# A change to a kernel

A Trainium2 kernel in raw Bass. Each change is traced through the code before it is run; then its result is given, and at the end why.

## The inputs

The reference program's inputs, by name, type and shape:

~~~text
x: float32 [2, 1024, 640]
ctx_768: float32 [2, 2048, 384]
L0_xattn_Wq: float32 [640, 640]
L0_xattn_Wk: float32 [384, 640]
L0_xattn_Wv: float32 [384, 640]
L0_xattn_Wq_ca: float32 [4, 640]
L0_xattn_Wk_ca: float32 [384, 640]
L0_xattn_Wv_ca: float32 [384, 640]
L0_xattn_Wout: float32 [640, 640]
L0_xattn_b_out: float32 [640]
~~~

## The kernel

This version passes the check below. Parts that the changes do not touch are left out, as marked.

~~~python
from contextlib import ExitStack
from dataclasses import dataclass
from typing import Callable
import concourse.bass as bass
from concourse import mybir
import numpy as np
F32 = mybir.dt.float32
F32R = mybir.dt.float32r
ALU = mybir.AluOpType
ACT = mybir.ActivationFunctionType
AX = mybir.AxisListType.X
P = 128
B, SQ, HID = 2, 1024, 640
SKV, CD, NT = 2048, 384, 4
SK = SKV - NT
NH = 8
D = HID // NH
SCALE = float(D) ** -0.5
MC, KC = HID // P, CD // P
HT = NH * NT
CH = 512
HALF = HID // 2
KT = SKV // P
LASTK = SK - (KT - 1) * P
ST = SQ // P
G = B * NH
DA = D + 1
LO_A = P - D
LO_B = D - LO_A
SHIFT = D + LO_B
RING = 5
MAX_FROM = 6
PB = 4
PF = 3
NA = 3
MXN = ST * SKV // CH
STEPS = MXN + 1
PHASE = 512
# ... lines 39 to 44 stand in the diff
GROUPS_AT = {("q", 1): (0, 1, 2, 3, 4), ("k", 2): (0, 2, 4), ("v", 2): (1, 4, 7), ("k", 3): (1,)}
def gather_index():
    return np.linspace(0, CD - 1, SQ).astype(np.int64)
def token_row(h):
    return 32 * (h % 4) + 16 * (h // 4)
def quarter(h):
    return slice(32 * (h % 4), 32 * (h % 4 + 1))
def products(a, b):
    return ((a[0], b[0]), (a[0], b[1]), (a[1], b[0]))
@dataclass
class Stage:
    sync: Callable
    gpsimd: Callable
    scalar: Callable
    vector: Callable
    tensor: Callable
class Scope:
    def __init__(self, nc, stack, sems):
# ... lines 63 to 77 left out
    def sem(self, name):
        return self.sems.enter_context(self.nc.semaphore(name))
class Heads:
    def __init__(self, s, spare, spare2, b1, eye, mrow):
        sb, sem = s.sb, s.sem
# ... lines 83 to 97 left out
        self.o_raw = [spare2[0:DA, 0:SQ], spare[0:DA, 0:SQ]]
# ... lines 99 to 101 left out
        self.o_act = sem("at_o_act")
# ... lines 103 to 178 left out
        at = mx_ps[n % 2]
        dve.wait_ge(self.mx_full, n + 1)
        if k < MXN:
            qt, c = divmod(k, SKV // CH)
            w = min(CH, SK - c * CH)
            dve.tensor_reduce(self.mpart[:, g % 2, qt, c:c + 1], at[:, 0:w], AX, ALU.max).then_inc(self.mx_done, 1)
        else:
            dve.tensor_copy(self.mrow[:, g % 2, :], at[0:ST, 0:P]).then_inc(self.mx_done, 1)
    def top(self, dve, g):
        p = g % 2
        dve.wait_ge(self.mx_done, g * STEPS + MXN)
        dve.tensor_reduce(self.mtop[:, p, :], self.mpart[:, p], AX, ALU.max).then_inc(self.mtop_done, 1)
        dve.wait_ge(self.mtop_done, g + 1)
        dve.tensor_scalar(self.mneg[:, p, :], self.mtop[:, p, :], -1.0, None, ALU.mult).then_inc(self.neg_done, 1)
        dve.wait_ge(self.neg_done, g + 1)
    def invert(self, dve, g):
        p = g % 2
        dve.wait_ge(self.den_in[p], (g // 2 + 1) * 16)
# ... lines 197 to 203 stand in the diff
        eng.dma_start(scratch["rden"][g:g + 1, :].rearrange("o (p j) -> p (o j)", p=P),
                      self.rden[p][:]).then_inc(self.rden_out, 16)
        eng.wait_ge(self.rden_out, (g + 1) * 16)
        if g:
            eng.wait_ge(self.norm_done, g)
        eng.dma_start(self.rbc[:, None, :], scratch["rden"][None, g:g + 1, :].to_broadcast([D, 1, SQ])
                      ).then_inc(self.rbc_in, 16)
    def normalise(self, pool, g):
        p = g % 2
        pool.wait_ge(self.rbc_in, (g + 1) * 16)
        pool.tensor_tensor(self.o_raw[p][0:D, :], self.o_raw[p][0:D, :], self.rbc[:], ALU.mult
                           ).then_inc(self.norm_done, 1)
        pool.wait_ge(self.norm_done, g + 1)
    def put(self, eng, scratch, g):
        p = g % 2
        eng.wait_ge(self.norm_done, g + 1)
        eng.dma_start(scratch["hs"][g * D:(g + 1) * D, :], self.o_raw[p][0:D, :]).then_inc(self.hs_out[p], 16)
def project(nc, outer, kept, w, d, scratch):
    NS = SKV // CH
    NQ = SQ // CH
    with ExitStack() as stack:
        s = Scope(nc, stack, outer.sems)
        ctx_f = [s.sb(f"ctx_f{i}", [P, 1, KC, CH]) for i in range(2)]
        ctx_s = [(s.sb(f"ctx_hi{i}", [P, KC, CH], F32R), s.sb(f"ctx_lo{i}", [P, KC, CH], F32R)) for i in range(2)]
        x_f = kept["x_f"]
        ca_f = kept["ca_f"]
        ca_raw, ca, ca1, marks = kept["ca_raw"], kept["ca"], kept["ca1"], kept["marks"]
        part = s.sb("pj_part", [P, NH * KC, 2])
        top = s.sb("pj_top", [P, NH * KC])
        x_s = (kept["x_hi"], kept["x_lo"])
        ring, v_t = w["ring"], w["v_t"]
        v_pair = [v_t[:, i].bitcast(F32R) for i in range(2)]
        banks = [s.psum(f"bank{i}", [P, CH]) for i in range(8)]
        u_all = kept["u"]
        ctx_in = [s.sem(f"pj_ctx_in{i}") for i in range(2)]
        ctx_hi, ctx_lo = s.sem("pj_ctx_hi"), s.sem("pj_ctx_lo")
        x_in, x_hi, x_lo = s.sem("pj_x_in"), s.sem("pj_x_hi"), s.sem("pj_x_lo")
        full, hi_done, done = s.sem("pj_full"), s.sem("pj_hi"), s.sem("pj_done")
        ring_out = [outer.sem(f"pj_ring_out{i}") for i in range(RING)]
        v_out = [outer.sem(f"pj_v_out{i}") for i in range(2)]
        w_in = [s.sem(f"pj_w_in{n}") for n in range(4)]
# ... lines 245 to 250 stand in the diff
        ca1_done = s.sem("pj_ca1")
        top_done, marks_in = s.sem("pj_top_done"), s.sem("pj_marks_in")
        flat = v_t[:].rearrange("p i a h t d -> p (i a h t d)")
        v_ones = s.sem("pj_v_ones")
        n_k = KC * HID
        stages = [("wk", flat[:, 0:n_k]), ("wv", flat[:, n_k:2 * n_k]),
                  ("wqca", flat[:, 2 * n_k:2 * n_k + MC * P]), ("wq", ca_f[:])]
        stages = [(n, v.rearrange("p (m n) -> p m n", m=w[n][0].shape[1])) for n, v in stages]
        jobs = []
        maxima = [(top, kc, u) for u in range(2) for top in range(NH // 4) for kc in range(KC)]
        def with_maxima(some, c):
            for i, job in enumerate(some):
                jobs.append(job)
                if i in GROUPS_AT.get((job[0], c), ()):
                    top, kc, u = maxima.pop(0)
                    jobs.extend(("m", u, (4 * top + r, kc, u)) for r in range(4))
        for c in range(NS):
            with_maxima([("k", c, m) for m in range(MC)], c)
# ... lines 269 to 287 left out
        def gpsimd(pool):
            pool.sem_inc(ctx_lo, 3)
            pool.sem_inc(x_lo, 1)
            for b in range(B):
                for c in range(NS):
                    if b == 0 and c == 1:
                        pool.wait_ge(w_in[3], 16)
                    if b == 0 and c == 2:
                        pool.wait_ge(ctx0_lo, KC)
                    pool.wait_ge(ctx_lo, b * NS + c + 1)
                    if b or c:
                        pool.dma_start(ctx_f[c % 2][:], ctxT[:, b:b + 1, :, c * CH:(c + 1) * CH]
                                       ).then_inc(ctx_in[c % 2], 16)
                    if c < NQ and (b or c):
                        q = c
                        if b == 0:
                            pool.wait_ge(full, last["v", 0] + 1 + NJ)
                        pool.wait_ge(x_lo, b * NQ + q + 1)
                        pool.dma_start(x_f[:], xT[:, bass.ds(b, 1), :, q * CH:(q + 1) * CH]
                                       ).then_inc(x_in, 16)
                    if b == 0 and c == 0:
                        pool.wait_ge(wk_lo, KC)
                        pool.wait_ge(w_lo, 2)
                        pool.memset(v_t[:, 0, :, :, :, D:DA], 1.0).then_inc(v_ones, 1)
                        pool.wait_ge(v_ones, 1)
                        pool.memset(v_t[:, 1, :, :, :, D:DA], 0.0).then_inc(v_ones, 1)
                    if b == 0 and c == 1:
                        pool.wait_ge(w_lo, 3)
                        pool.dma_start(ca_raw[:].rearrange("p (b n) -> p b n", b=B),
                                       d["ca_rows"].rearrange("b k n -> k b n")).then_inc(ca_in, 16)
            pool.wait_ge(ca1_done, NH)
            pool.wait_ge(top_done, 2 * B)
            shift_tokens(pool, kept, ca1, B - 1)
        def sync(sp):
            for k in range(KC):
                sp.dma_start(stages[0][1][:, k, :], d["wk"][k * P:(k + 1) * P, :]).then_inc(wk_in[k], 16)
            for n, (name, stage) in list(enumerate(stages))[1:]:
                sp.dma_start(stage, d[name].rearrange("(m p) n -> p m n", p=P)).then_inc(w_in[n], 16)
                if name == "wqca":
                    sp.dma_start(marks[:], d["marks"]).then_inc(marks_in, 16)
                    sp.dma_start(x_f[:], xT[:, 0:1, :, 0:CH]).then_inc(x0_in, 16)
            for b in range(B):
                nr = ns = 0
                for n, (kind, c, m) in enumerate(jobs):
# ... lines 332 to 342 left out
                    if kind in "kq":
# ... lines 344 to 347 left out
                        at = (bass.ds(b * HID + m * P, P), slice(c * CH, (c + 1) * CH))
                        sp.wait_ge(hi_done, b * NSP + ns + 1)
                        sp.dma_start(to[0][at], hi[:].bitcast(F32)).then_inc(ring_out[nr % RING], 16)
                        sp.wait_ge(done, b * NJ + n + 1 + 8)
# ... lines 352 to 355 left out
                    if kind == "v" and m[0] == CH // P - 1:
# ... lines 357 to 359 left out
                        sp.wait_ge(done, b * NJ + n + 1 + 8)
# ... lines 361 to 365 left out
        def scalar(act):
            for k in range(KC):
                act.dma_start(ctx_f[0][:, :, k, :], ctxT[:, 0:1, k, 0:CH]).then_inc(ctx0_in[k], 16)
            for i in range(RING):
                act.sem_inc(ring_out[i], 32)
            def split_ctx(b, c):
                act.wait_ge(ctx_in[c % 2], (b * (NS // 2) + c // 2 + c % 2) * 16)
                act.wait_ge(full, b * NJ + read_ctx(c - 2))
                act.activation(ctx_s[c % 2][0][:], ctx_f[c % 2][:, 0], ACT.Copy).then_inc(ctx_hi, 1)
            def split_x(b, q):
                if b or q:
                    act.wait_ge(x_in, (b * NQ + q) * 16)
                else:
                    act.wait_ge(x0_in, 16)
                act.wait_ge(full, b * NJ + read_x(q - 1))
                act.activation(x_s[0][:], x_f[:, 0], ACT.Copy).then_inc(x_hi, 1)
            def split_ca():
                act.wait_ge(ca_in, 16)
                act.activation(ca[:], ca_raw[:], ACT.Identity, scale=marks[:, 3:4]).then_inc(ca_hi, 1)
            def spread_ca(h):
                if h == 0:
                    act.wait_ge(ca_lo, 1)
                spread_tokens(act, kept, ca1, B - 1, h).then_inc(ca1_done, 1)
# ... lines 389 to 396 stand in the diff
                act.activation(w[name][0][:], stage, ACT.Copy).then_inc(w_hi, 1)
            split_w(1)
            split_w(2)
            split_x(0, 0)
            for b in range(B):
                nr = 0
                for n, (kind, c, m) in enumerate(jobs):
                    if kind == "k" and m == 0 and c < NS - 1 and (b or c):
                        split_ctx(b, c + 1)
                    if (b, kind, c, m) == (0, "q", 0, 0):
                        split_ctx(0, 1)
                    if (b, kind, c, m) == (0, "v", 0, (0, 0)):
                        split_w(3)
                    if kind == "k" and m == 0 and c == NS - 1 and b < B - 1:
                        split_ctx(b + 1, 0)
                    if kind == "v" and m == (0, 0) and c == NS - 1 and b < B - 1:
                        split_x(b + 1, 0)
                    if kind == "k" and m == 0 and c == 1:
# ... lines 415 to 422 left out
                    if kind == "v":
                        t, u = m
                        if b == 0 and c == 0 and t == 0 and u == 0:
                            act.wait_ge(wk_lo, KC)
                            act.wait_ge(w_lo, 2)
                        if t == 0 and (b or c):
                            act.wait_ge(v_out[u], (b * NS + c) * 32)
                        act.activation(v_pair[0][:, u, :, t, 0:D],
                                       banks[n % 8][:, 0:HALF].rearrange("p (h d) -> p h d", d=D), ACT.Copy
                                       ).then_inc(hi_done, 1)
                    elif kind == "u":
                        if b == 0 and c == 0:
                            act.wait_ge(marks_in, 16)
                        dst = u_all[:, bass.ds(b * SQ + c * CH, CH)]
                        act.activation(dst, banks[n % 8][:], ACT.Identity, bias=marks[:, 2:3], scale=marks[:, 0:1]
                                       ).then_inc(hi_done, 1)
                    else:
                        act.wait_ge(ring_out[nr % RING], (b * (NR // RING) + nr // RING + 1) * 32)
                        act.activation(ring[nr % RING][0][:], banks[n % 8][:], ACT.Copy).then_inc(hi_done, 1)
# ... lines 442 to 447 stand in the diff
            def split_x(b, q):
                dve.wait_ge(x_hi, b * NQ + q + 1)
                hi, lo = x_s
                dve.tensor_tensor(lo[:], x_f[:, 0], hi[:].bitcast(F32), ALU.subtract).then_inc(x_lo, 1)
            def split_ca():
                dve.wait_ge(ca_hi, 1)
                dve.scalar_tensor_tensor(out=ca[:], in0=ca_raw[:], scalar=marks[:, 4:5],
                                         in1=ca[:].bitcast(F32), op0=ALU.mult, op1=ALU.add).then_inc(ca_lo, 1)
            def negate_top(b):
                dve.wait_ge(done, b * NJ + last_m + 1 + 8)
                dve.tensor_reduce(top[:], part[:], AX, ALU.max).then_inc(top_done, 1)
# ... lines 459 to 465 stand in the diff
                                  ALU.subtract).then_inc(ctx0_lo, 1)
                hi, lo = w["wk"]
                dve.wait_ge(wk_hi, k + 1)
                dve.tensor_tensor(lo[:, k, :], stages[0][1][:, k, :], hi[:, k, :].bitcast(F32),
                                  ALU.subtract).then_inc(wk_lo, 1)
            def split_w(n):
                name, stage = stages[n]
                dve.wait_ge(w_hi, n)
                dve.tensor_tensor(w[name][1][:], stage, w[name][0][:].bitcast(F32),
                                  ALU.subtract).then_inc(w_lo, 1)
            split_w(1)
            split_w(2)
            split_x(0, 0)
            for b in range(B):
                nr = ns = 0
                for n, (kind, c, m) in enumerate(jobs):
                    if kind == "k" and m == 0 and c < NS - 1 and (b or c):
                        split_ctx(b, c + 1)
# ... lines 484 to 495 left out
                    bank = banks[n % 8]
                    if kind == "m":
                        h, kc, u = m
                        dve.wait_ge(full, b * NJ + n + 1 + NJ)
                        dve.tensor_reduce(part[:, h * KC + kc, u:u + 1], bank[:], AX, ALU.max).then_inc(done, 1)
                        if n == last_m:
                            negate_top(b)
                        continue
                    dve.wait_ge(hi_done, b * NSP + ns + 1)
                    if kind == "v":
                        t, u = m
                        at = (slice(None), u, slice(None), t, slice(0, D))
                        dve.tensor_tensor(v_pair[1][at], bank[:, 0:HALF].rearrange("p (h d) -> p h d", d=D),
                                          v_pair[0][at].bitcast(F32), ALU.subtract).then_inc(done, 1)
                    elif kind == "u":
                        if b == 0 and c == 0:
                            dve.wait_ge(marks_in, 16)
                        dst = u_all[:, bass.ds(b * SQ + c * CH, CH)]
                        dve.scalar_tensor_tensor(out=dst, in0=bank[:], scalar=marks[:, 1:2], in1=dst.bitcast(F32),
                                                 op0=ALU.mult, op1=ALU.add).then_inc(done, 1)
                    else:
                        hi, lo = ring[nr % RING]
                        dve.tensor_tensor(lo[:], bank[:], hi[:].bitcast(F32), ALU.subtract).then_inc(done, 1)
# ... lines 519 to 525 stand in the diff
                            pe.wait_ge(ctx0_hi, k + 1)
                            pe.wait_ge(wk_hi, k + 1)
                        elif i == 1:
# ... lines 529 to 539 stand in the diff
                for n, (kind, c, m) in enumerate(jobs):
                    bank = banks[n % 8]
                    if b == 0 and kind == "k" and c == 0:
                        if m == 0:
                            first_keys()
                        continue
                    if b == 0 and c == 0 and m in (0, (0, 0)) and kind != "m":
                        pe.wait_ge(w_lo, {"v": 1, "q": 3, "u": 3}[kind])
                    if kind == "k" and m == 0:
                        pe.wait_ge(ctx_lo, b * NS + c + 1 + 2)
                    if kind == "q" and m == 0:
                        pe.wait_ge(x_lo, b * NQ + c + 1 + 1)
                    pe.wait_ge(done, b * NJ + n + 1)
                    if kind == "m":
                        h, kc, u = m
                        if (h, kc) == (0, 0):
                            pe.wait_ge(ca_lo, 1)
                            pe.wait_ge(done, b * NJ + last["u", u] + 1 + 8)
# ... lines 558 to 563 left out
                    mm = None
                    for k in range(nk):
                        if kind == "k":
                            pairs = [(a[:, k, m * P:(m + 1) * P], y[:, k, :])
                                     for a, y in products(w["wk"], ctx_s[c % 2])]
                            to = bank[:]
                        elif kind == "v":
                            t, u = m
                            pairs = [(a[:, k, t * P:(t + 1) * P], y[:, k, u * HALF:(u + 1) * HALF])
                                     for a, y in products(ctx_s[c % 2], w["wv"])]
                            to = bank[:, 0:HALF]
# ... lines 575 to 580 left out
                        for i, (a, y) in enumerate(pairs):
                            mm = pe.matmul(to, a, y, start=k == 0 and i == 0, stop=k == nk - 1 and i == 2)
                    mm.then_inc(full, 1)
        def written(eng):
            eng.wait_ge(full, (B + 1) * NJ)
            for i in range(RING):
                eng.wait_ge(ring_out[i], 32 + B * NR // RING * 32)
            for i in range(2):
                eng.wait_ge(v_out[i], B * NS * 32)
        def evicted(pe, left):
            pe.wait_ge(done, B * NJ + 8 - left)
        return Stage(sync, gpsimd, scalar, vector, tensor), written, evicted
def spread_tokens(act, kept, to, b, h):
    at = (b * 2 + h // 4) * CD
    return act.activation(to[:, h * CD:(h + 1) * CD], kept["ca"][:, at:at + CD].bitcast(F32), ACT.Copy,
                          scale=kept["marks"][:, 5 + h % 4:6 + h % 4])
def shift_tokens(eng, kept, ca, b):
    for h in range(NH):
        r = token_row(h) + 3 * NT
        row = ca[r:r + 1, h * CD:(h + 1) * CD].rearrange("o (p c) -> o p c", c=KC)
        eng.dma_start(row.bitcast(F32), kept["ntop"][:, b, h * KC:(h + 1) * KC].bitcast(F32)
                      ).then_inc(kept["ntop_in"][b][h], 16)
def tokens(nc, outer, kept, at, written, evicted, d, scratch):
    with ExitStack() as stack:
# ... lines 605 to 646 left out
        for c in range(KC):
            q = np.flatnonzero(idx // P == c)
            lo, hi = int(q[0]), int(q[-1]) + 1
            cuts = [lo, CH, hi] if lo < CH < hi else [lo, hi]
            spans += [(c, a, z) for a, z in zip(cuts, cuts[1:])]
        order = (1, 0)
        heads = [(b, h) for b in order for h in range(NH)]
        rows = lambda a: a.rearrange("(m p) n -> p m n", p=P)
# ... lines 655 to 659 left out
        def sync(sp):
# ... lines 661 to 668 left out
            sp.dma_start(wout[:], rows(d["wout"])).then_inc(wout_in, 16)
# ... lines 670 to 693 left out
        def scalar(act):
            def raw_out(n):
# ... lines 696 to 698 left out
                act.activation(raw[n % 2][:], acc_ps[n % 2], ACT.Copy).then_inc(raw_done, 1)
# ... lines 700 to 703 left out
            def vw_out(u):
                act.wait_ge(vw_full, u + 1)
                for b in range(B):
                    act.activation(kept["vw"][:, b, u * HALF:(u + 1) * HALF], f_ps[u][:, 0:HALF], ACT.Copy
                                   ).then_inc(vw_hi, 1)
            def first_copy():
                b = order[0]
                act.wait_ge(g_full, 1)
                act.activation(kept["p2g"][:, b, :], s_ps[b][:].rearrange("p u n -> p (u n)"), ACT.Copy
# ... lines 713 to 732 left out
        def last_copy(act):
            b = order[-1]
            act.wait_ge(g_full, B)
            act.activation(kept["p2g"][:, b, :], s_ps[b][:].rearrange("p u n -> p (u n)"), ACT.Copy
                           ).then_inc(g_done, 1)
        def vector(dve):
# ... lines 739 to 743 left out
            def fold(n):
# ... lines 745 to 747 left out
                for c in range(KC):
# ... lines 749 to 751 left out
                    else:
                        chained(dve.scalar_tensor_tensor(out=s2[:, b, c, :], in0=t_ps[n % 2][:, c, 0:HT], scalar=r,
                                                         in1=s2[:, b, c, :], op0=ALU.mult, op1=ALU.add))
# ... lines 755 to 759 left out
            def weigh(i, b):
                v = s2[:, b].rearrange("p c (h t) -> p (c h) t", t=NT)
                dve.wait_ge(e2_done, i + 1)
                chained(dve.tensor_reduce(t2[:, b, :], v, AX, ALU.add))
# ... lines 764 to 770 left out
            def low_vw(u):
                cols = slice(u * HALF, (u + 1) * HALF)
                dve.wait_ge(vw_hi, B * (u + 1))
                for b in range(B):
                    own, low = slice(b * HT, (b + 1) * HT), slice((b + 1) * HT, (b + 2) * HT)
                    dve.tensor_tensor(kept["vw"][low, b, cols], f_ps[u][own, 0:HALF],
                                      kept["vw"][own, b, cols].bitcast(F32), ALU.subtract).then_inc(vw_done, 1)
# ... lines 778 to 812 left out
        def tensor(pe):
            def fold_tokens(group):
# ... lines 815 to 818 left out
                for c in range(KC):
                    mm = pe.matmul(f_ps[i][:, m * B * NT:(m + 1) * B * NT], wt[:, c, m * P:(m + 1) * P],
                                   caT[:, c, :], start=c == 0, stop=c == KC - 1)
                if m == MC - 1:
                    mm.then_inc(tok_full, 1)
            def fold_keys():
                pe.wait_ge(wqT_in, 16)
                pe.wait_ge(bd_done, 3 * B)
                for h in range(NH):
                    for m in range(MC):
                        mm = pe.matmul(f_ps[0][0:D, h * B * HT:(h + 1) * B * HT], wqT[:, m, h * D:(h + 1) * D],
                                       bd[0][:, m].rearrange("p b h t -> p (b h t)"),
                                       start=m == 0, stop=m == MC - 1)
                mm.then_inc(wk2_full, 1)
            def fold_values(u):
                pe.wait_ge(wout_in, 16)
                pe.wait_ge(bd_done, 3 * B)
                for m in range(MC):
                    own = bd[1][:, m].rearrange("p r b h t -> p (r b h t)")
                    mm = pe.matmul(f_ps[u][:, 0:HALF], own, wout[:, m, u * HALF:(u + 1) * HALF],
                                   start=m == 0, stop=m == MC - 1)
                mm.then_inc(vw_full, 1)
            def first_gather():
# ... lines 842 to 845 left out
                for c, a, z in spans:
                    mm = pe.matmul(s_ps[b][:, a // CH, a % CH:a % CH + z - a],
                                   p2[:, b, c].rearrange("p r h t -> p (r h t)"),
                                   onehot[:, a:z], start=True, stop=True)
                mm.then_inc(g_full, 1)
            def scores(k):
# ... lines 852 to 859 left out
                for t in range(2):
                    st = 2 * j + t
                    mm = pe.matmul(s_ps[k % 2][:, t, 0:CD],
                                   kept["u"][:, b * SQ + st * P:b * SQ + (st + 1) * P],
                                   ca[b][:, h * CD:(h + 1) * CD], start=True, stop=True)
                mm.then_inc(s_full, 1)
            def token_scores(n):
# ... lines 867 to 870 left out
                for c in range(KC):
                    mm = pe.matmul(t_ps[n % 2][:, c, :], raw[n % 2][:, c * P:(c + 1) * P],
                                   kept["wk2"][:, b, h, :], start=True, stop=True)
                mm.then_inc(t_full, 1)
            total = len(heads) * pairs
            scores(0)
            for k in range(total):
# ... lines 878 to 889 left out
                for t in range(2):
                    mm = pe.matmul(acc_ps[n % 2], xn[b][:, 2 * j + t, h, :], p1[k % 3][:, t, :],
                                   start=j == 0 and t == 0, stop=j == pairs - 1 and t == 1)
                mm.then_inc(pv_done, 1)
# ... lines 894 to 909 left out
        def last_gather(pe):
# ... lines 911 to 913 left out
            for c, a, z in spans:
                mm = pe.matmul(s_ps[b][:, a // CH, a % CH:a % CH + z - a],
                               p2[:, b, c].rearrange("p r h t -> p (r h t)"),
                               onehot[:, a:z], start=True, stop=True)
            mm.then_inc(g_full, 1)
        def folded_values(pe):
            pe.wait_ge(vw_done, 2 * B)
        def gathered(eng, n):
            eng.wait_ge(g_done, n)
        return Stage(sync, gpsimd, scalar, vector, tensor), (folded_values, gathered, last_gather, last_copy)
def pieces(n):
# ... lines 925 to 928 left out
    rows = [None, (g, MXN)] if t == 0 and g < G else []
    return rows + ([(g + 1, each * t + k) for k in range(each)] if g + 1 < G else [])
def attend(nc, outer, kept, at, wout, tokens_end, d, scratch):
    assert sum(FIRST_PIECES) == MXN and len(FIRST_PIECES) == KT - EARLY
    folded_values, gathered, last_gather, last_copy = tokens_end
    with ExitStack() as stack:
        s = Scope(nc, stack, outer.sems)
        at.second(s)
        v_s, o_raw = at.v_s, at.o_raw
# ... lines 938 to 942 left out
        at.prob_hi = prob_hi
# ... lines 944 to 947 left out
        o_ps = wide[3][0:DA].rearrange("p u n -> p (u n)")
        at.wide = wide
# ... lines 950 to 952 left out
        N = G * KT
        keys = lambda n: P if n % KT < KT - 1 else LASTK
        on_pool = [n % KT in POOL_T and n < N - KT for n in range(N)]
        def wait_low(eng, n):
            if on_pool[n]:
                eng.wait_ge(pl_pool, on_pool[:n + 1].count(True))
            else:
                eng.wait_ge(pl_dve, on_pool[:n + 1].count(False))
        def make_low(eng, n, sem):
            r = keys(n)
            eng.wait_ge(e_done, n + 1)
            eng.tensor_tensor(pl[n % PB][0:r, :], prob[n % PF][0:r, :], ph[n % PB][0:r, :].bitcast(F32),
                              ALU.subtract).then_inc(sem, 1)
        def sync(sp, prefetch):
# ... lines 967 to 973 left out
            for g in range(1, G):
                sp.wait_ge(s_full, g * KT)
                if g + 2 < G:
                    at.load_a(sp, scratch, g + 2)
                else:
                    prefetch(sp, g + 2 - G)
                if g + 1 < G:
                    at.load_b(sp, scratch, g + 1)
                at.spread(sp, scratch, g - 1)
                if g + 1 < G:
# ... lines 984 to 986 left out
                if g + 1 < G:
                    at.shift(sp, g + 1)
        def gpsimd(pool):
            def split_wout(k):
# ... lines 991 to 996 left out
                else:
                    pool.wait_ge(wout_in, 16)
                    pool.tensor_tensor(hi[:, m, :], wout_f[:, m, :], at.one[:].to_broadcast([P, HID]),
# ... lines 1000 to 1008 left out
                    split_wout(g - 1)
                if t == 11 and g:
                    at.normalise(pool, g - 1)
            pool.wait_ge(wout_lo, MC)
        def scalar(act):
            def exp(n, between=lambda: None):
                r = keys(n)
                act.wait_ge(s_full, n + 1)
                if n >= PB:
                    act.wait_ge(pv_done, n + 1 - PB)
                act.activation(ph[n % PB][0:r, :], s_ps[n % 2][0:r, :], ACT.Exp, scale=SCALE
                               ).then_inc(ph_done, 1)
                between()
                if n >= PF:
                    wait_low(act, n - PF)
                act.activation(prob[n % PF][0:r, :], s_ps[n % 2][0:r, :], ACT.Exp, scale=SCALE
                               ).then_inc(e_done, 1)
            def take(g):
# ... lines 1027 to 1033 stand in the diff
            for n in range(N):
                g, t = divmod(n, KT)
                between = (lambda: take(g)) if t == KT - 1 else (lambda: None)
                if n + 2 < N:
                    exp(n + 2, between)
                else:
                    between()
        def vector(dve, early_split):
            def split(n):
                if n < N and not on_pool[n]:
                    make_low(dve, n, pl_dve)
            split(0)
            for n in range(N):
                g, t = divmod(n, KT)
                todo = [piece for piece in pieces(n) if piece]
                first = SPLIT_AT if todo and todo[0][1] < MXN else 0
                for h, k in todo[:first]:
                    at.max_piece(dve, mx_ps, h, k)
# ... lines 1052 to 1058 left out
                if g == G - 1:
                    early_split(dve, t)
        def tensor(pe):
            def scores(n, between):
                g, t = divmod(n, KT)
                r = keys(n)
                if t == 0:
                    at.a_loaded(pe, g)
                    pe.wait_ge(at.qkb_in[g % 2], (g // 2 + 1) * 64)
                    pe.wait_ge(at.neg_in[g % 2], (g // 2 + 1) * 16)
                if n >= 2:
                    pe.wait_ge(e_done, n - 1)
                for a, y, first in ((at.keys_a(g), at.queries_a(g), True), (at.keys_b(g), at.queries_b(g), False)):
                    rows = P if first else SHIFT + 1
                    for u in range(2):
                        mm = pe.matmul(s_ps[n % 2][0:r, u * CH:(u + 1) * CH], a[0:rows, t * P:t * P + r],
                                       y[0:rows, u * CH:(u + 1) * CH], start=first, stop=not first)
                    if first:
                        between()
                mm.then_inc(s_full, 1)
            def values(n, between):
                g, t = divmod(n, KT)
# ... lines 1081 to 1094 stand in the diff
                    if m < 2:
                        between()
                mm.then_inc(pv_done, 1)
            pe.wait_ge(at.kb_ones, 1)
            gathered(pe, 1)
            scores(0, lambda: None)
            last_gather(pe)
            folded_values(pe)
            scores(1, lambda: None)
            for n in range(N):
                todo = pieces(n)
                def between():
                    piece = todo.pop(0) if todo else None
                    if piece:
                        at.score_piece(pe, mx_ps, *piece)
                if n == 0:
                    values(n, lambda: None)
                    gathered(pe, B)
                if n + 2 < N:
                    scores(n + 2, between)
                if n:
                    values(n, between)
                while todo:
                    between()
        return Stage(sync, gpsimd, scalar, vector, tensor)
def output(nc, outer, kept, at, wout, d, scratch, out):
    with ExitStack() as stack:
        s = Scope(nc, stack, outer.sems)
        bias = kept["u_flat"][:, 0:HID]
        x_t = [kept["u_flat"][:, (1 + i) * HID:(2 + i) * HID] for i in range(2)]
        o_t = [a[:, 0:HID] for a in kept["probs"]]
        NO, NU, TU, NT_OUT = len(o_t), B * SQ // CH, CH // P, B * ST
        unit = lambda a: a[:, 0:MC * CH].rearrange("p (m n) -> p m n", m=MC)
        values = lambda p: at.v_s[p][:].rearrange("p i t d -> p (i t d)")
        whole = [unit(a) for a in (at.a[1], at.b[0], at.a[0], values(1))]
        high = [unit(a) for a in (at.a[2], values(0), at.b[1], at.prob_hi[:].rearrange("p i n -> p (i n)"))]
# ... lines 1131 to 1142 stand in the diff
        def load_x(eng, n):
            b, t = divmod(n, ST)
            eng.dma_start(x_t[n % 2], d["x"][b, t * P:(t + 1) * P, :]).then_inc(x_in[n % 2], 16)
        def prefetch(sp, i):
            if i == 0:
                for p in range(2):
                    sp.wait_ge(at.hs_out[p], 16 * NH // 2)
            load_unit(sp, i)
            if i == 0:
                sp.dma_start(bias, d["bias"].to_broadcast([P, HID])).then_inc(bias_in, 16)
                for n in range(2):
                    load_x(sp, n)
        def high_part(dve, i, m):
            if m == 0:
                dve.wait_ge(hs_in[i], 16)
            dve.tensor_copy(high[i][:, m], whole[i][:, m].bitcast(F32)).then_inc(hi[i], 1)
        def low_part(dve, i, m):
            dve.wait_ge(hi[i], m + 1)
            dve.tensor_tensor(whole[i][:, m], whole[i][:, m].bitcast(F32), high[i][:, m].bitcast(F32),
                              ALU.subtract).then_inc(lo[i], 1)
        def early_split(dve, t):
            first = KT - 2 * MC
            if t == first:
                dve.wait_ge(at.s_full, (G - 1) * KT)
            if t == first + MC:
                dve.wait_ge(at.pv_done, (G - 1) * KT)
            if t >= first:
                i, m = divmod(t - first, MC)
                high_part(dve, i, m)
                low_part(dve, i, m)
        def sync(sp):
            at.spread(sp, scratch, G - 1)
            at.put(sp, scratch, G - 1)
            for p in range(2):
                sp.wait_ge(at.hs_out[p], 16 * G // 2)
            sp.wait_ge(at.s_full, N)
# ... lines 1179 to 1184 stand in the diff
                pool.tensor_tensor(x_t[n % 2], x_t[n % 2], bias, ALU.add).then_inc(xb, 1)
            pool.wait_ge(bias_in, 16)
            pool.wait_ge(lo[1], MC)
            for n in range(2):
                add_bias(n)
            at.normalise(pool, G - 1)
            for n in range(2, NT_OUT):
                add_bias(n)
# ... lines 1193 to 1199 stand in the diff
                i = {TU: 2, TU + 2: 3}.get(n)
                if i:
                    act.wait_ge(hs_in[i], 16)
# ... lines 1203 to 1213 stand in the diff
                dve.wait_ge(full, n + 1)
                dve.wait_ge(xb, n + 1)
                if n >= NO:
                    dve.wait_ge(o_out[n % NO], 16 * (n // NO))
                u = lambda a: a.rearrange("p (u n) -> p u n", u=2)
                ps = at.wide[SLOTS[n % 4]]
# ... lines 1220 to 1229 stand in the diff
                    for m in range(MC):
                        low_part(dve, i, m)
        def tensor(pe):
            for n in range(NT_OUT):
                i, t = divmod(n, TU)
                b, q = divmod(n, ST)
                ps = at.wide[SLOTS[n % 4]]
                if n == 0:
                    pe.wait_ge(at.mx_done, G * STEPS)
# ... lines 1239 to 1260 stand in the diff
    dram = lambda name, shape: nc.dram_tensor(name, shape, F32, kind="Internal").ap()
    scratch = {
        "kh": dram("k_hi_d", [B * HID, SKV]), "kl": dram("k_lo_d", [B * HID, SKV]),
        "qh": dram("q_hi_d", [B * HID, SQ]), "ql": dram("q_lo_d", [B * HID, SQ]),
        "vh": dram("v_hi_d", [G, P, KT * DA]), "vl": dram("v_lo_d", [G, P, KT * DA]), "hs": dram("heads_d", [B * HID, SQ]), "rden": dram("rden_d", [G, SQ]),
    }
    with ExitStack() as stack:
        s = Scope(nc, stack, stack)
        marks, ntop = s.sb("marks", [P, 9]), s.sb("ntop", [P, B, NH * KC], F32R)
        s.align("first_pad")
        u = s.place_before("u", [P, B * SQ], F32R)
        u_flat = s.sb("u_place", [P, B * SQ])
        ca_raw, ca = s.place_row(("ca_raw", [P, B * 2 * CD], F32), ("ca", [P, B * 2 * CD], F32R))
        ca_f = s.sb("ca_f", [P, MC * HID])
        n_x, n_k, n_p = ST * NH * DA, KC * HID, 2 * CD
        n_c, n_m = KC * B * NT, MC * NH
        _, eye = s.place_row(("x_f_used", [P, n_k + n_c + n_m + CD], F32), ("eye", [P, P], F32R))
        x_f = s.sb("x_f", [P, 1, MC, CH])
        kept = {
            "u": u, "u_flat": u_flat, "ca_f": ca_f, "ca_raw": ca_raw, "ca": ca,
            "marks": marks, "ntop": ntop,
            "ca_in": s.sem("ca_in"), "ca_lo": s.sem("ca_lo"),
            "x_f": x_f,
            "small_in": s.sem("small_in"),
# ... lines 1285 to 1287 left out
        wq_store = s.place_before("wq_store", [P, 2, MC, HID], F32R)
        wq_flat = s.sb("wq_place", [P, 2 * MC * HID])
# ... lines 1290 to 1302 left out
        kept["wqT"] = s.place_before("wqT", [P, MC, HID])
        b1 = s.place_before("b1", [P, SKV + SQ], F32R)
        s.sb("wqT_place", [P, MC * HID])
# ... lines 1306 to 1311 left out
        with ExitStack() as inner:
# ... lines 1313 to 1315 left out
            v_t = ws.sb("v_t", [P, 2, 2, NH // 2, CH // P, DA])
            ws.align("v_t_pad")
            w = {"ring": ring, "v_t": v_t, "wq": (wq_store[:, 0], wq_store[:, 1]), "wk": pair("wk", KC, HID),
                 "wv": pair("wv", KC, HID), "wqca": (ws.sb("wqca_hi", [P, MC, P], F32R), wqca_lo)}
            projecting, written, evicted = project(nc, s, kept, w, d, scratch)
        kept |= {
            "wk2": s.sb("wk2", [DA, B, NH, HT + 2]), "wk2_pad": s.align("wk2_pad"),
            "vw": s.sb("vw", [P, B, HID], F32R),
            "p2g": s.sb("p2g", [P, B, SQ], F32R),
        }
        at = Heads(s, x_flat, x_hi_flat, b1, eye, mrow)
# ... lines 1327 to 1361 left out
def layouts(x, ctx, Wq, Wk, Wv, Wq_ca, Wk_ca, Wv_ca, Wout, b_out):
# ... lines 1363 to 1367 left out
    for h in range(NH):
# ... lines 1369 to 1372 left out
        low_u, low_ca = slice(r + 2 * NT, r + 3 * NT), slice(r + NT, r + 2 * NT)
# ... lines 1374 to 1385 left out
    return {
        "x": x, "x_ones": x_ones.reshape(B, SQ, NH * DA), "xT": x.transpose(0, 2, 1), "ctxT": ctx.transpose(0, 2, 1),
        "wq": Wq, "wqT": Wq.T, "wk": Wk, "wv": Wv, "wkca": Wk_ca, "wvca": Wv_ca, "wout": Wout,
        "bias": b_out.reshape(1, HID), "caT": ca.transpose(2, 0, 1).reshape(CD, B * NT),
        "wqca": wqca.reshape(HID, P), "ca_rows": ca_rows.reshape(B, P, 2 * CD), "marks": marks,
        "mask": mask.reshape(HID, NH), "wk2_frame": frame, "onehot": onehot, "eye": np.eye(P, dtype=np.float32),
    }
def kernel(x, ctx_768, L0_xattn_Wq, L0_xattn_Wk, L0_xattn_Wv, L0_xattn_Wq_ca, L0_xattn_Wk_ca,
# ... lines 1394 to 1403 left out
    out = nc.dram_tensor("out", (B, SQ, HID), F32, kind="ExternalOutput").ap()
# ... lines 1405 to 1407 left out
~~~

## The check

Each version is built for the chip and then run in the instruction-level simulator with its race detector on. The run must end, and the outputs must be finite and agree with the reference within bounds. A version can fail by a data race, a semaphore race, a deadlock, NaN or inf, wrong values, a read of memory that it has not written, or a refusal by the build. The simulator fills memory that was never written with NaN and refuses most reads of bytes that still belong to an earlier tile.

## Change 1, to the kernel above

~~~diff
--- before.py
+++ after.py
@@ -39,6 +39,7 @@
 FIRST_PIECES = (2, 3, 2, 3, 3, 2, 3, 3, 2, 3, 3, 3)
 EARLY = 4
 POOL_T = (4, 9, 14)
+WARM = 10
 SPLIT_AT = 1
 SLOTS = (1, 2, 0, 3)
 FOLD_AT = {0: (0, 1, 2), 1: (3, 4, 5), 2: (6, 7), 3: (8, 9)}
@@ -197,7 +198,7 @@
         dve.reciprocal(self.rden[p][:], self.den[p][:]).then_inc(self.rden_done[p], 1)
     def spread(self, eng, scratch, g):
         p = g % 2
-        eng.wait_ge(self.o_act, g + 1)
+        eng.wait_ge(self.o_act, 2 * (g + 1))
         eng.dma_start(self.den[p][:], self.o_raw[p][D:DA, :].rearrange("o (p j) -> o p j", p=P)
                       ).then_inc(self.den_in[p], 16)
         eng.wait_ge(self.rden_done[p], g // 2 + 1)
@@ -245,6 +246,8 @@
         wk_in = [s.sem(f"pj_wk_in{k}") for k in range(KC)]
         ctx0_in, x0_in = [s.sem(f"pj_ctx0_in{k}") for k in range(KC)], s.sem("pj_x0_in")
         wk_hi, wk_lo = s.sem("pj_wk_hi"), s.sem("pj_wk_lo")
+        warm_ready, warm_read = s.sem("pj_warm_ready"), s.sem("pj_warm_read")
+        warm = ctx_s[1][1][:, 0, :]
         ctx0_hi, ctx0_lo = s.sem("pj_ctx0_hi"), s.sem("pj_ctx0_lo")
         w_hi, w_lo = s.sem("pj_w_hi"), s.sem("pj_w_lo")
         ca_in, ca_hi, ca_lo = kept["ca_in"], s.sem("pj_ca_hi"), kept["ca_lo"]
@@ -389,8 +392,6 @@
             for k in range(KC):
                 act.wait_ge(ctx0_in[k], 16)
                 act.activation(ctx_s[0][0][:, k, :], ctx_f[0][:, 0, k, :], ACT.Copy).then_inc(ctx0_hi, 1)
-                act.wait_ge(wk_in[k], 16)
-                act.activation(w["wk"][0][:, k, :], stages[0][1][:, k, :], ACT.Copy).then_inc(wk_hi, 1)
             def split_w(n):
                 name, stage = stages[n]
                 act.wait_ge(w_in[n], 16)
@@ -442,6 +443,8 @@
                         nr += 1
         def vector(dve):
             def split_ctx(b, c):
+                if (b, c) == (0, 1):
+                    dve.wait_ge(warm_read, 1)
                 dve.wait_ge(ctx_hi, b * NS + c)
                 hi, lo = ctx_s[c % 2]
                 dve.tensor_tensor(lo[:], ctx_f[c % 2][:, 0], hi[:].bitcast(F32), ALU.subtract).then_inc(ctx_lo, 1)
@@ -459,7 +462,10 @@
                 dve.wait_ge(top_done, b * 2 + 1)
                 dve.tensor_scalar(kept["ntop"][:, b, :], top[:], -1.0, None, ALU.mult).then_inc(top_done, 1)
                 dve.wait_ge(top_done, b * 2 + 2)
+            dve.memset(warm.bitcast(F32), 0.0).then_inc(warm_ready, 1)
             for k in range(KC):
+                dve.wait_ge(wk_in[k], 16)
+                dve.tensor_copy(w["wk"][0][:, k, :], stages[0][1][:, k, :]).then_inc(wk_hi, 1)
                 hi, lo = ctx_s[0]
                 dve.wait_ge(ctx0_hi, k + 1)
                 dve.tensor_tensor(lo[:, k, :], ctx_f[0][:, 0, k, :], hi[:, k, :].bitcast(F32),
@@ -519,7 +525,15 @@
                         nr += 1
                     ns += 1
         def tensor(pe):
+            def warm_up():
+                pe.wait_ge(warm_ready, 1)
+                for i in range(WARM):
+                    mm = pe.matmul(banks[7][:], warm[:, 0:P], warm, start=True, stop=True)
+                mm.then_inc(warm_read, 1)
             def first_keys():
+                pe.wait_ge(ctx0_in[0], 16)
+                pe.wait_ge(wk_in[0], 16)
+                pe.matmul(banks[0][:], stages[0][1][:, 0, 0:P], ctx_f[0][:, 0, 0, :], start=True, stop=False)
                 for k in range(KC):
                     for i, (a, y) in enumerate(products(w["wk"], ctx_s[0])):
                         if i == 0:
@@ -529,11 +543,12 @@
                             pe.wait_ge(ctx0_lo, k + 1)
                         else:
                             pe.wait_ge(wk_lo, k + 1)
-                        for m in range(MC):
+                        for m in range(1 if k == 0 else 0, MC):
                             mm = pe.matmul(banks[m][:], a[:, k, m * P:(m + 1) * P], y[:, k, :],
                                            start=k == 0 and i == 0, stop=k == KC - 1 and i == 2)
                             if k == KC - 1 and i == 2:
                                 mm.then_inc(full, 1)
+            warm_up()
             pe.sem_inc(done, 8)
             pe.sem_inc(full, NJ)
             for b in range(B):
@@ -1027,7 +1042,9 @@
                 act.wait_ge(pv_done, (g + 1) * KT)
                 if g >= 2:
                     act.wait_ge(at.hs_out[g % 2], 16 * (g // 2))
-                act.activation(o_raw[g % 2][:], o_ps, ACT.Copy).then_inc(at.o_act, 1)
+                for u in range(2):
+                    half = slice(u * CH, (u + 1) * CH)
+                    act.activation(o_raw[g % 2][:, half], o_ps[:, half], ACT.Copy).then_inc(at.o_act, 1)
             exp(0)
             last_copy(act)
             exp(1)
@@ -1081,14 +1098,14 @@
                 r = keys(n)
                 if t == 0:
                     pe.wait_ge(at.v_in[g % 2], (g // 2 + 1) * 32)
-                    if g:
-                        pe.wait_ge(at.o_act, g)
                 pe.wait_ge(ph_done, n + 1)
                 hi, lo = v_s[g % 2][:, 0], v_s[g % 2][:, 1]
                 for m, (a, y) in enumerate(((hi, ph), (lo, ph), (hi, pl))):
                     if y is pl:
                         wait_low(pe, n)
                     for u in range(2):
+                        if t == 0 and m == 0 and g:
+                            pe.wait_ge(at.o_act, 2 * (g - 1) + u + 1)
                         mm = pe.matmul(o_ps[:, u * CH:(u + 1) * CH], a[0:r, t, :],
                                        y[n % PB][0:r, u * CH:(u + 1) * CH],
                                        start=t == 0 and m == 0, stop=t == KT - 1 and m == 2)
@@ -1131,12 +1148,13 @@
         hs_v = scratch["hs"].rearrange("(b m p) q -> b p m q", m=MC, p=P)
         halves = SQ // CH
         N, LAST = G * KT, NT_OUT - 1
+        CUT = CH
         bias_in = s.sem("o_bias_in")
         hs_in = [s.sem(f"o_hs_in{i}") for i in range(NU)]
         x_in = [s.sem(f"o_x_in{p}") for p in range(2)]
         hi, lo = [s.sem(f"o_hi{i}") for i in range(NU)], [s.sem(f"o_lo{i}") for i in range(NU)]
         xb, full, done = s.sem("o_xb"), s.sem("o_full"), s.sem("o_done")
-        o_out = [s.sem(f"o_out{i}") for i in range(NO)]
+        o_out, last_out = [s.sem(f"o_out{i}") for i in range(NO)], s.sem("o_last_out")
         def load_unit(sp, i):
             b, q = divmod(i, halves)
             sp.dma_start(whole[i].bitcast(F32), hs_v[b, :, :, q * CH:(q + 1) * CH]).then_inc(hs_in[i], 16)
@@ -1179,6 +1197,9 @@
             load_unit(sp, 2)
             sp.wait_ge(at.pv_done, N)
             load_unit(sp, 3)
+            sp.wait_ge(done, NT_OUT + 1)
+            sp.dma_start(out[LAST * P:(LAST + 1) * P, CUT:HID], o_t[LAST % NO][:, CUT:HID]).then_inc(last_out, 16)
+            sp.wait_ge(last_out, 16)
         def gpsimd(pool):
             def add_bias(n):
                 pool.wait_ge(x_in[n % 2], (n // 2 + 1) * 16)
@@ -1193,7 +1214,7 @@
         def scalar(act):
             for n in range(NT_OUT):
                 act.wait_ge(done, n + 1)
-                rows, cols = slice(n * P, (n + 1) * P), slice(0, HALF if n == LAST else HID)
+                rows, cols = slice(n * P, (n + 1) * P), slice(0, CUT if n == LAST else HID)
                 act.dma_start(out[rows, cols], o_t[n % NO][:, cols]).then_inc(o_out[n % NO], 16)
                 if n + 2 < NT_OUT:
                     load_x(act, n + 2)
@@ -1203,11 +1224,8 @@
                     if i == NU - 1:
                         act.wait_ge(at.pv_done, N)
                     act.activation(high[i], whole[i].bitcast(F32), ACT.Copy).then_inc(hi[i], MC)
-            act.wait_ge(done, NT_OUT + 1)
-            act.dma_start(out[LAST * P:(LAST + 1) * P, HALF:HID], o_t[LAST % NO][:, HALF:HID]
-                          ).then_inc(o_out[LAST % NO], 16)
             for i in range(NO):
-                act.wait_ge(o_out[i], 16 * (len(range(i, NT_OUT, NO)) + (i == LAST % NO)))
+                act.wait_ge(o_out[i], 16 * len(range(i, NT_OUT, NO)))
         def vector(dve):
             at.invert(dve, G - 1)
             for n in range(NT_OUT):
@@ -1220,10 +1238,10 @@
                 if n < LAST:
                     dve.tensor_tensor(u(o_t[n % NO]), ps[:, :, 0:HALF], u(x_t[n % 2]), ALU.add).then_inc(done, 1)
                 else:
-                    dve.tensor_tensor(o_t[n % NO][:, 0:HALF], ps[:, 0, 0:HALF], x_t[n % 2][:, 0:HALF], ALU.add
+                    dve.tensor_tensor(o_t[n % NO][:, 0:CUT], ps[:, 0, 0:CUT], x_t[n % 2][:, 0:CUT], ALU.add
                                       ).then_inc(done, 1)
                     dve.wait_ge(full, n + 2)
-                    dve.tensor_tensor(o_t[n % NO][:, HALF:HID], ps[:, 1, 0:HALF], x_t[n % 2][:, HALF:HID], ALU.add
+                    dve.tensor_tensor(o_t[n % NO][:, CUT:HID], ps[:, 1, 0:HID - CUT], x_t[n % 2][:, CUT:HID], ALU.add
                                       ).then_inc(done, 1)
                 i = {TU + 1: 2, TU + 3: 3}.get(n)
                 if i:
@@ -1239,22 +1257,23 @@
                 elif n < 3:
                     pe.wait_ge(at.e_done, N - 2 + n)
                 elif n == 3:
-                    pe.wait_ge(at.o_act, G)
+                    pe.wait_ge(at.o_act, 2 * G)
                 else:
                     pe.wait_ge(done, n - 3)
                 if t == 0:
                     pe.wait_ge(lo[i], MC)
                     pe.wait_ge(hi[i], MC)
                 tokens_of = slice(t * P, (t + 1) * P)
+                cuts = (0, HALF, HID) if n < LAST else (0, CUT, HID)
                 for us in ((0, 1),) if n < LAST else ((0,), (1,)):
                     for m in range(MC):
                         for k, (a, y) in enumerate(products((high[i], whole[i]), wout)):
                             for u in us:
-                                pe.matmul(ps[:, u, 0:HALF], a[:, m, tokens_of], y[:, m, u * HALF:(u + 1) * HALF],
-                                          start=m == 0 and k == 0, stop=False)
+                                pe.matmul(ps[:, u, 0:cuts[u + 1] - cuts[u]], a[:, m, tokens_of],
+                                          y[:, m, cuts[u]:cuts[u + 1]], start=m == 0 and k == 0, stop=False)
                     for u in us:
-                        mm = pe.matmul(ps[:, u, 0:HALF], kept["p2g"][:, b, q * P:(q + 1) * P],
-                                       kept["vw"][:, b, u * HALF:(u + 1) * HALF], start=False, stop=True)
+                        mm = pe.matmul(ps[:, u, 0:cuts[u + 1] - cuts[u]], kept["p2g"][:, b, q * P:(q + 1) * P],
+                                       kept["vw"][:, b, cuts[u]:cuts[u + 1]], start=False, stop=True)
                     mm.then_inc(full, 1)
         return Stage(sync, gpsimd, scalar, vector, tensor), prefetch, early_split
 def program(nc, d, out):
~~~

### Trace

**Step 1. The hunks, in order.**
1. `WARM = 10`: a constant.
2. `spread`: waits `o_act` for `2 * (g + 1)`.
3. `project`: semaphores `warm_ready` and `warm_read`; `warm` is a view of `ctx_s[1][1][:, 0, :]`.
4. Scalar: the two wk split lines are removed (`wk_in` wait, `wk_hi` increment).
5. Vector `split_ctx`: for (0, 1) it waits `warm_read`.
6. Vector prologue: memset of `warm`; `wk` hi is now a `tensor_copy`, with the `wk_in` wait and `wk_hi` increment.
7. Tensor: `warm_up` on bank 7; a plain fp32 matmul into bank 0 from `stages[0][1][:, 0, 0:P]` and `ctx_f[0][:, 0, 0, :]`; the m loop starts at 1 for k = 0.
8. `take`: two half copies, two increments of `o_act`.
9. `values`: the `o_act` wait moves into the u loop.
10. `output`: `CUT = 512`, `last_out`; the last store's second part moves to sync; the last tile is cut at 512; the `3` slot waits `2 * G`.

**Step 2. `o_act`.** `take(g)` increments twice, so after head g the count is 2g + 2. `spread` for g = 0 waits 2, for g = 7 waits 16, for g = 15 waits 32. `values` at t = 0, m = 0 waits `2 * (g - 1) + u + 1`: g = 1 gives 1 and then 2; g = 15 gives 29 and 30. Half u of `o_ps` is 512 fp32, a whole bank, so TensorE may begin bank 0 while ScalarE reads bank 1. The Trainium skill's PSUM page makes collisions a matter of bank and quadrant, and the banks differ here. The final wait `2 * G` = 32 covers both halves. The printed uses agree.

**Step 3. The output tail.** LAST = 15. `cuts = (0, 512, 640)`: u = 0 writes 512 columns, exactly one bank, and u = 1 writes 128 columns. Each pass of `us` ends in `mm.then_inc(full, 1)`, so `full` reaches 16 and then 17. VectorE waits `n + 1` = 16, then `n + 2` = 17, and reads `ps[:, 1, 0:128]`. `done` reaches 16 and then 17 = `NT_OUT + 1`. ScalarE stores 0:512 on 16; sync stores 512:640 on 17 and waits `last_out`. The store count on `o_out` falls to `len(range(i, NT_OUT, NO))`, which matches one store per tile. The row ranges are disjoint in columns. Nothing fails here.

**Step 4. Moving the wk split to VectorE.** For each k: `dve.wait_ge(wk_in[k], 16)`, copy, `wk_hi` +1, then `wait_ge(ctx0_hi, k + 1)`, subtract, then `wait_ge(wk_hi, k + 1)`, subtract. VectorE's read of its own output is therefore behind the semaphore. ScalarE still increments `ctx0_hi` on its own, so no cycle arises. `wk_hi` ends at KC = 3, incremented by one engine only. TensorE's waits on `wk_hi` keep their values.

**Step 5. `warm`.** VectorE memsets 512 elements and increments `warm_ready`; TensorE waits 1, runs ten matmuls `banks[7][:], warm[:, 0:P], warm` with shapes [128, 128] and [128, 512], and the last increments `warm_read`. Matmuls complete in program order, so one increment covers all ten. The next writer of `ctx_s[1][1]` is `split_ctx(0, 1)`, which waits `warm_read`. Bank 7's later users come after on TensorE with their own `start`. Whether the builder accepts an F32R operand filled through an F32 view is not something the Trainium skill says; that stays open.

**Step 6. The fp32 matmul's arithmetic.** It is `start=True, stop=False` on bank 0 with K = 128. It stands for the three products of k = 0, m = 0. The loop `range(1 if k == 0 else 0, MC)` then runs m = 1..4 for k = 0, each bank with its own `start`, and m = 0 rejoins at k = 1 with `start=False`. Bank 0 gets k = 1 and 2 added to the fp32 product. The sum is right, and `stop` and `full` at k = 2 are unchanged.

**Step 7. Who next overwrites what that matmul reads?** TensorE did not read either staging buffer in the old lines; now it reads both.

First `ctx_f[0]`. Its next writer is the pool DMA at b = 0, c = 2. Before that, at c = 1, pool runs `pool.wait_ge(full, last["v", 0] + 1 + NJ)`. TensorE adds NJ by `sem_inc`, and the remaining increments come from jobs after the fp32 matmul, so the write is ordered after the read.

Next `stages[0][1]`. It is `flat[:, 0:n_k]`, a view of `v_t` with shape [P, 2, 2, 4, 4, 81]. The slice `[:, 0, 0:P]` is flat elements 0 to 127 of each partition. Pool at b = 0, c = 0 runs:

`pool.wait_ge(wk_lo, KC)`, `pool.wait_ge(w_lo, 2)`, `pool.memset(v_t[:, 0, :, :, :, D:DA], 1.0)`.

D = 80, so the memset writes flat elements 80, 161, 242 and so on, in all 128 partitions. Element 80 lies inside 0..127. The two accesses overlap.

**Step 8. Is there any order between the read and the memset?** The c = 0 `ctx_lo` wait asks 1, and pool's own `sem_inc(ctx_lo, 3)` meets it. `wk_lo` = 3 is VectorE's, after `wk_in`, `ctx0_in` and `ctx0_hi`. `w_lo` = 2 comes from `split_w(1)` and `split_w(2)` on VectorE, which wait `w_hi` from ScalarE, which waits `w_in` from sync. Sync issues those loads without a printed wait. None of these waits depends on TensorE.

Could `warm_read` close it? VectorE waits on it only in `split_ctx(0, 1)`, in the job loop after `split_w(2)`; and it is incremented before the fp32 matmul anyway. Could `full` close it? Pool's first `full` wait is at c = 1, after both memsets. So TensorE could be still in `warm_up` while pool writes 1.0 over row element 80 of `wk`; nothing orders them. In the old lines only ScalarE and VectorE read this staging, and `wk_lo` covered both.

The later writer of low elements, ScalarE's `v_pair[0]` copy, follows a v job's bank; its `full` wait lies in left-out lines, and the memset already decides.

**Step 9. Weighing.** The counts for `o_act`, `done`, `full` and `wk_hi` agree, and the tail split is sound. One fault remains: TensorE's read of `stages[0][1][:, 0, 0:P]` against the pool memset of `v_t[..., D:DA]`, overlapping at flat element 80 with no chain of waits between them. The loads that feed `w_lo` will probably be late enough to leave values right, so an unordered pair reported by the race detector is the expected first failure. A build refusal over the warm operand is the lesser alternative.

Verdict before the run: it fails with a data race (chance of passing: 6 in 100).

### Result

The version failed with a data race.

~~~text
RaceCondition: Single-core race (core 0)
WRITE(v_t) without proper synchronization with prior op READ(v_t) which is PE instruction #11, but this WRITE is only synchronized with PE instructions through #0.
Prior Instruction I-5516 :  PE Matmult wait:S[pj_wk_in0]>=16 out=[dt.float32@bank0_set:[[512, 128], [1, 512]]] in=[dt.float32@ctx_f0_set:[[1536, 128], [1, 512]], dt.float32@v_t_set:[[5184, 128], [1, 128]]] start_tensor_calc=True stop_tensor_calc=False tile_size=(128, 128) tile_position=(0, 0) 
Current Instruction I-786 :  PL Memset wait:S[pj_w_lo]>=2 out=[dt.float32@v_t_set+80:[[5184, 128], [81, 32]]] mode=Const constant=1065353216  update:S[pj_v_ones]++1
~~~

## Trying a fix

Steps 7 and 8 found this fault: PE instruction #11 is the fp32 matmul reading `v_t` elements 0 to 127, I-786 the Pool memset starting at +80. The memset needs that matmul's own completion, which a second increment of `warm_read` supplies without a new semaphore.

~~~diff
--- before.py
+++ after.py
@@ -312,4 +312,5 @@
                         pool.wait_ge(wk_lo, KC)
                         pool.wait_ge(w_lo, 2)
+                        pool.wait_ge(warm_read, 2)
                         pool.memset(v_t[:, 0, :, :, :, D:DA], 1.0).then_inc(v_ones, 1)
                         pool.wait_ge(v_ones, 1)
@@ -534,5 +535,6 @@
                 pe.wait_ge(ctx0_in[0], 16)
                 pe.wait_ge(wk_in[0], 16)
-                pe.matmul(banks[0][:], stages[0][1][:, 0, 0:P], ctx_f[0][:, 0, 0, :], start=True, stop=False)
+                pe.matmul(banks[0][:], stages[0][1][:, 0, 0:P], ctx_f[0][:, 0, 0, :], start=True, stop=False
+                          ).then_inc(warm_read, 1)
                 for k in range(KC):
                     for i, (a, y) in enumerate(products(w["wk"], ctx_s[0])):
~~~

Count 2 arrives only when the fp32 matmul completes, so the memset follows its read. VectorE still waits for 1, and the second increment comes after the counted one on TensorE. The matmul waits on loads and `warm_ready`, never on Pool, so no cycle forms. ScalarE's later `v_pair[0]` writes likely wait on `full` in left-out lines. A hidden fault there or in the halved `o_act` counts is the remaining risk. Chance of passing: 88 in 100.

The patched version passed the check.

The passing run confirms the added order; the patched version was not run on a chip. It cures the fault and keeps the change whole. What it gives up is the freedom of both memsets, and of Pool's later work, to run before the matmul ends. By the printed lines, a wait by VectorE for the same count before `split_w(2)` would also do, through `w_lo`; that was not run. The forecast's ScalarE `full` wait remains a guess at left-out lines. The `o_act` counts that it calls halved are doubled; it is the copies that are halved.

## Why change 1 failed

The deciding rule is the Trainium skill's architecture page: engines run in parallel and synchronise only through semaphores. Before the change no printed TensorE line read this staging; only the ScalarE and VectorE lines of the split did, and `wk_lo` covered both. A chip can be harmed: if Pool came first, element 80 of every partition's first `wk` block would read 1.0. The sync loads that `w_lo` waits behind probably make that order unlikely; not run.

The trace in hindsight. The verdict before the run was right: steps 7 and 8 decide and hold. The result settles step 5's doubt for `warm`, since the failing version and the patched version both built with it filled by a memset through an F32 view. Step 8's placing of `split_ctx(0, 1)` on VectorE rests on left-out lines, as does the ScalarE `full` wait that step 8 set aside; neither decides. Step 9's "will probably be late enough" is a guess about timing, not run.

To carry over. When an engine is newly made to read a buffer whose bytes are written again later, as under a view of another tile, list every later writer of those bytes and check that its waits, directly or through other waits, come after the new reader's completion, since waits that covered the old readers need not cover the new one.
